# A change to a kernel

A Trainium2 kernel in raw Bass. Each change is traced through the code before it is run; then its result is given, and at the end why.

## The inputs

From the reference program:

~~~python
kernel_name = 'mk_adaln_d1_jaxref_r8_70c74a'
_drawn_inputs = setup_inputs
def setup_inputs(seed: int=0):
    np.random.seed(seed)
    _w = jnp.asarray
    def _L0_attn_setup():
        import math
        import jax, jax.numpy as jnp
        import numpy as np
        HEADS = 16
        key = jax.random.key(seed)
        k1, k2, k3, k4, k5 = jax.random.split(key, 5)
        B, S, D = (2, 256, 128)
        return {'x': jax.random.normal(k1, (B, S, D), dtype=jnp.float32), 'Wqkv': jax.random.normal(k2, (3 * D, D), dtype=jnp.float32) * (1.0 / math.sqrt(D)), 'bqkv': jax.random.normal(k3, (3 * D,), dtype=jnp.float32) * 0.02, 'Wo': jax.random.normal(k4, (D, D), dtype=jnp.float32) * (1.0 / math.sqrt(D)), 'bo': jax.random.normal(k5, (D,), dtype=jnp.float32) * 0.02}
    _L0_attn_in = _L0_attn_setup()
    def _L0_ffn_setup():
        import jax, jax.numpy as jnp
        import numpy as np
        K_TOP = 2
        key = jax.random.key(seed)
        k1, k2, k3 = jax.random.split(key, 3)
        B, S, H, E = (4, 256, 128, 8)
        hidden_states = jax.random.normal(k1, (B, S, H), dtype=jnp.float32)
        router_w = jax.random.normal(k2, (E, H), dtype=jnp.float32) * 0.02
        expert_weights = jax.random.normal(k3, (E, H, H), dtype=jnp.float32) * 0.02
        return {'hidden_states': hidden_states, 'router_w': router_w, 'expert_weights': expert_weights}
    _L0_ffn_in = _L0_ffn_setup()
    _L0_c = _w((lambda *s: np.random.randn(*s).astype(np.float32) * 0.05)(4, 128))
    _L0_wmod = _w((lambda *s: np.random.randn(*s).astype(np.float32) * 0.05)(128, 6 * 128) * 128 ** (-0.5))
    _d = {'L0_attn_x': _L0_attn_in['x'], 'L0_attn_Wqkv': _L0_attn_in['Wqkv'], 'L0_attn_bqkv': _L0_attn_in['bqkv'], 'L0_attn_Wo': _L0_attn_in['Wo'], 'L0_attn_bo': _L0_attn_in['bo'], 'L0_ffn_router_w': _L0_ffn_in['router_w'], 'L0_ffn_expert_weights': _L0_ffn_in['expert_weights'], 'L0_c': _L0_c, 'L0_wmod': _L0_wmod}
    _x0 = _d['L0_attn_x']
    _d['L0_attn_x'] = jax.random.normal(jax.random.fold_in(jax.random.key(seed), 1), (4, 1024, 128), dtype=_x0.dtype)
    del _x0
    return _d
def setup_inputs(seed=0):
    import zlib
    import numpy as np
    out = dict(_drawn_inputs(seed))
    spreads = {}
    factors = {'L0_attn_bqkv': 26.499, 'L0_attn_bo': 8.0}
    for name, (base, spread) in spreads.items():
        noise = np.random.default_rng([zlib.crc32(name.encode()), seed]).standard_normal(out[name].shape)
        drawn = base * np.exp(spread * noise) if base else spread * noise
        out[name] = jnp.asarray(drawn.astype(out[name].dtype))
    for name, factor in factors.items():
        out[name] = (out[name] * factor).astype(out[name].dtype)
    return out
~~~

## The kernel

This version passes the check below. Parts that the changes do not touch are left out, as marked.

~~~python
from contextlib import ExitStack
import concourse.bass as bass
from concourse import mybir
ALU = mybir.AluOpType
ACT = mybir.ActivationFunctionType
AX = mybir.AxisListType
F32 = mybir.dt.float32
F32R = mybir.dt.float32r
U32 = mybir.dt.uint32
I32 = mybir.dt.int32
P = 128
HEADS = 16
# ... lines 13 to 19 left out
SHIFT_ROW = 32
STACK_ROWS = 34
SETUP_CT, SETUP_SILU, SETUP_WQKV, SETUP_MOD, SETUP_COLUMNS, SETUP_ALL = 1, 4, 5, 6, 10, 11
def reached(eng, sem, count):
    if not isinstance(count, int) or count > 0:
        eng.wait_ge(sem, count)
def reached_apart(eng, sem, count, past, past_count):
    if not isinstance(count, int):
        count = eng.to_reg(count)
        eng.wait_ge(past, past_count)
    reached(eng, sem, count)
def spread(ap, axis, n):
    ap = ap.unsqueeze(axis)
    shape = list(ap.shape)
    shape[axis] = n
    return ap.broadcast_to(shape)
def adaln_block(nc, x, Wqkv, bqkv, Wo, bo, router_w, expert_w, c, wmod, out):
    B, S, D = x.shape
    hd = D // HEADS
    J = HEADS
    R = S // HEADS
    G = P // R
    T = B * S // P
    TB = S // P
    NE = router_w.shape[0]
    TOK = R * J
    KT = TOK // P
    HALF = TOK // 2
    JH = J // 2
    SCALE = float(hd) ** -0.5
    assert D == P and hd == 8 and G == 2 and HALF == 512 and T % 2 == 0
# ... lines 51 to 56 stand in the diff
            return ctx.enter_context(nc.sbuf_tensor(name, shape, dt))
        def sem(name):
            return ctx.enter_context(nc.semaphore(name))
        x_all = sb("x_all", [P, T, D])
        out_all = sb("out_all", [P, T, D])
        ident = sb("ident", [P, P])
        wqkv_in = sb("wqkv_in", [P, 3, D])
        wo_in = sb("wo_in", [P, D])
        router_in = sb("router_in", [NE, D])
# ... lines 66 to 68 left out
        bqkv_rows = sb("bqkv_rows", [P, 3 * D])
        bo_rows = sb("bo_rows", [P, D])
# ... lines 71 to 78 stand in the diff
        c_exp1 = sb("c_exp1", [P, B])
        c_sig = sb("c_sig", [P, B])
        siluT = sb("siluT", [P, B])
        mod_tab = sb("mod_tab", [P, T, 4])
        gate_flag = sb("gate_flag", [P, 2 * B])
        gate_sign = sb("gate_sign", [P, 2 * B])
# ... lines 85 to 101 stand in the diff
        rstd1 = sb("rstd1", [P, 1])
        xhat = sb("xhat", [P, D])
# ... lines 104 to 115 stand in the diff
        bounds = sb("bounds", [P, 2])
        half = sb("half", [P, 2])
# ... lines 118 to 122 left out
        key_stack = sb("key_stack", [P, 2, G, J, R], F32R)
# ... lines 124 to 126 left out
        max_neg = sb("max_neg", [P, G * KT])
        max_hi = sb("max_hi", [P, G * KT], F32R)
# ... lines 129 to 137 stand in the diff
        moments2 = sb("moments2", [P, 2])
        var_eps2 = sb("var_eps2", [P, 1])
        rstd2 = sb("rstd2", [P, 1])
        x1hat = sb("x1hat", [P, D])
        h2T = sb("h2T", [P, P])
# ... lines 143 to 165 left out
        ps_scores = ctx.enter_context(nc.psum_tensor("ps_scores", [P, G, TOK], F32))
# ... lines 167 to 181 stand in the diff
            qkT_done qk_hi_done qk_parts_done values_done
# ... lines 183 to 189 stand in the diff
            coef0_done coef1_done coef_done
            base_done mix4_done mix2_done mixed_done out_done
        """.split()
        ev = {n: sem(n) for n in names}
        scores_ready = [[sem(f"scores_ready_{k}_{g}") for g in range(G)] for k in range(KT)]
        probs_ready = [[sem(f"probs_ready_{k}_{g}") for g in range(G)] for k in range(KT)]
        pv_done = [sem(f"pv_done_{k}") for k in range(KT)]
        experts_done = [sem(f"experts_done_{k}") for k in range(2)]
        weighted_done = [sem(f"weighted_done_{k}") for k in range(2)]
# ... lines 199 to 212 stand in the diff
        def times(eng, t, n):
            return t * n if isinstance(t, int) else eng.to_reg(t * n)
# ... lines 215 to 218 left out
        def _(sp):
# ... lines 220 to 224 left out
            for h in range(2):
                sp.dma_start(bqk_cols[h * R:(h + 1) * R, 0:1], bias_parts[0, h], allow_slow_non_contiguous=True).then_inc(bias_cols_loaded, 16)
# ... lines 227 to 232 stand in the diff
                reached(sp, k_loaded, loaded_before)
# ... lines 234 to 240 left out
            def read_stacks(u1, parity, scores_before):
# ... lines 242 to 253 left out
                for h in range(2):
                    rows = q_scr[h].rearrange("a (d i) c -> (a d) (i c)", d=hd)
                    for rep in range(2):
                        p0 = h * 64 + rep * 16
                        sp.dma_start(queries[p0:p0 + 16, parity].rearrange("p i g r -> p (i g r)"),
# ... lines 259 to 270 stand in the diff
                dst = out_tiles[w] if isinstance(w, int) else out_tiles[bass.ds(w, 1)]
                if isinstance(w, int):
                    sp.dma_start(dst, src).then_inc(out_stored, 16)
# ... lines 274 to 288 stand in the diff
        def _(pool):
            g = nc.gpsimd
            g.memset(ident[:], 0.0).then_inc(ident0, 1)
# ... lines 292 to 294 left out
            for e in range(NE):
# ... lines 296 to 302 stand in the diff
            pool.wait_ge(pool_consts, 1)
            for n in range(G):
                g.memset(head_far[n * R:(n + 1) * R, n:n + 1], 0.0).then_inc(pool_consts, 1)
                pool.wait_ge(pool_consts, 2 + n)
            def rstd(u1, stats, var_eps, out_, done_in, done_var, done_out):
                reached_apart(pool, ev[done_in], u1, x_rest, 16)
                g.tensor_scalar(var_eps[:], stats[:, 1:2], EPS, 1.0, ALU.add, ALU.mult).then_inc(ev[done_var], 1)
                reached(pool, ev[done_var], u1)
                g.tensor_tensor(out_[:], var_eps[:], minus_half[:], ALU.pow).then_inc(ev[done_out], 1)
            def squares_of_tile(u1):
                reached(pool, ev["qkT_done"], u1)
                flat, src = squares[:].rearrange("p c t -> p (c t)"), qkT[:].rearrange("p c t -> p (c t)")
                g.tensor_tensor(flat, src, src, ALU.mult).then_inc(ev["squares_done"], 1)
            def bounds_of_tile(u1, parity):
# ... lines 317 to 328 left out
                g.tensor_scalar(minus_if[:], span[:], SPAN_MAX, -1.0 / SCALE, ALU.is_le, ALU.mult).then_inc(ev["bounded_done"], 1)
# ... lines 330 to 339 stand in the diff
                    p0 = 64 * h + SHIFT_ROW
                    rows = slice(p0, p0 + 2)
                    g.tensor_scalar(query_stack[rows, parity].rearrange("p i g r -> p (i g r)"),
                                    ones_col[rows, :].broadcast_to([2, JH * G * R]), shift[rows, :], row_mask[rows, :],
                                    ALU.mult, ALU.mult).then_inc(ev["shift_rows_done"], 1)
                reached_apart(pool, ev["shift_rows_done"], rows_count, x_rest, 16)
            rstd(1, moments1, var_eps1, rstd1, "moments1_done", "var1_done", "rstd1_done")
# ... lines 347 to 358 stand in the diff
                pool.wait_ge(setup_dve, SETUP_ALL)
# ... lines 360 to 369 left out
                g.tensor_tensor(dst, src, bias, ALU.add).then_inc(ev["x_gated_done"], 1)
            def mix(w, w1):
# ... lines 372 to 380 left out
                if isinstance(w, int):
                    g.tensor_tensor(out_all[:, w, :], base[:], mixed[:], ALU.add).then_inc(ev["out_done"], 1)
                else:
# ... lines 384 to 407 stand in the diff
                mix(T - 1, T)
            tiles(pool, tile, last)
        @block.scalar
# ... lines 411 to 416 stand in the diff
            def tile(t, parity, before, after):
                t1 = plus(act, t, 1)
                for k in range(KT):
                    for g in range(G):
                        reached(act, scores_ready[k][g], t1)
# ... lines 422 to 430 stand in the diff
                for _ in range(n):
# ... lines 432 to 450 left out
            def setup_columns():
                pe.wait_ge(setup_dve, SETUP_MOD)
                for chunk in range(2, 6):
# ... lines 454 to 463 stand in the diff
                                          gate_cols[:, n:n + 1].broadcast_to([P, P]), ident[:], start=True, stop=True)
                mm.then_inc(setup_pe, 1)
            def a_transpose(u1):
                reached(pe, ev["xhat_done"], u1)
                nc.tensor.transpose(ps_a[:, 0:P], xhat[:], ident[:]).then_inc(ev["xhatT_done"], 1)
            def a_project(u1):
# ... lines 470 to 478 left out
            def a_norms(u1):
                reached(pe, ev["squares_done"], u1)
                for n in range(2):
                    mm = nc.tensor.matmul(ps_a[:, n * J:(n + 1) * J], squares[:, n, :], head_sum[:, n, :], start=True, stop=True)
                mm.then_inc(ev["norms_done"], 1)
            def a_normT(u1):
                reached(pe, ev["norm_max_done"], u1)
# ... lines 486 to 492 stand in the diff
                reached(pe, k_loaded, loaded)
# ... lines 494 to 534 left out
            def weigh(t, t1, parity, k):
# ... lines 536 to 538 left out
                for g in range(G):
                    reached(pe, probs_ready[k][g], t1)
                    for h in range(2):
                        q = 32 * (2 * g + h)
                        mm = nc.tensor.matmul(ps_attn[q:q + 32, :], values[:, parity, g, k, :],
# ... lines 544 to 572 stand in the diff
                nc.tensor.matmul(ps_c[:, 1, 0:NE], h2T[:], routerT[:], start=True, stop=True).then_inc(ev["logits_done"], 1)
            def c_experts(w, w1, pair):
# ... lines 575 to 580 stand in the diff
                e0, n = pair * NE // 4, (pair % 2) * 2 * D
# ... lines 582 to 585 left out
                mm = nc.tensor.matmul(ps_c[:, pair // 2, n:n + 2 * D], h2T[:], rhs, start=True, stop=True)
                if pair % 2:
                    mm.then_inc(experts_done[pair // 2], 1)
# ... lines 589 to 595 stand in the diff
                        m_stage(t1, 1 - parity, t1)
                    for g in range(G):
                        if k < KT - 1:
                            scores(t1, parity, k + 1, g, t1)
# ... lines 600 to 648 stand in the diff
                for pair in range(4):
                    c_experts(w, T, pair)
            setup_first()
# ... lines 652 to 658 stand in the diff
            a_norm_spread(1)
# ... lines 660 to 662 left out
            a_transpose(2)
# ... lines 664 to 676 stand in the diff
            v = nc.vector
            def step(ins):
                step.n += 1
                ins.then_inc(setup_dve, 1)
                dve.wait_ge(setup_dve, step.n)
# ... lines 682 to 689 stand in the diff
                reached_apart(dve, ev["stats1_done"], u1, x_rest, 16)
                v.bn_aggr(moments1[:], stats1[:]).then_inc(ev["moments1_done"], 1)
# ... lines 692 to 697 left out
            def mod_col(u, k):
                return mod_tab[:, u, k:k + 1] if isinstance(u, int) else \
                    mod_tab[:, bass.ds(u, 1), k:k + 1].rearrange("p a k -> p (a k)")
# ... lines 701 to 728 left out
            def a_norm_top(u1):
                reached(dve, ev["normT_done"], u1)
                v.tensor_reduce(norm_top[:], ps_a[0:2 + G, 0:P], AX.X, ALU.max).then_inc(ev["norm_top_done"], 1)
                reached(dve, ev["norm_top_done"], u1)
                v.tensor_scalar(norm_diag[:], norm_mix[:], norm_top[:], None, ALU.mult).then_inc(ev["norm_diag_done"], 1)
# ... lines 734 to 740 stand in the diff
            def m_stage(u, parity, is_bounded):
                with dve.If(is_bounded == 0):
# ... lines 743 to 753 left out
                    for h in range(2):
                        rows = slice(64 * h + SHIFT_ROW, 64 * h + SHIFT_ROW + 2)
                        v.tensor_copy(query_stack[rows, parity].rearrange("p i g r -> p g i r"),
                                      ps_scores[rows, :, 0:HALF].rearrange("p g (i r) -> p g i r", r=R)).then_inc(m_taken, 1)
# ... lines 758 to 780 stand in the diff
                v.bn_aggr(moments2[:], stats2[:]).then_inc(ev["moments2_done"], 1)
            def c_x1hat(w1):
                reached(dve, ev["rstd2_done"], w1)
                reached(dve, ev["moments2_done"], w1)
                v.tensor_scalar(x1hat[:], x1[:], moments2[:, 0:1], rstd2[:], ALU.subtract, ALU.mult)\
# ... lines 786 to 792 stand in the diff
                v.max(top_logits[:], ps_c[:, 1, 0:NE]).then_inc(ev["top_logits_done"], 1)
                reached(dve, ev["top_logits_done"], w1)
                v.tensor_scalar(logits0[:], ps_c[:, 1, 0:NE], top_logits[:, 0:1], None, ALU.subtract)\
                    .then_inc(ev["logits0_done"], 1)
            def c_router_top(w1):
# ... lines 798 to 827 left out
            def c_base(w, w1):
                b = batch_of(dve, w)
                reached(dve, ev["bias_w_done"], w1)
                reached(dve, ev["out_done"], w)
                gate = gates[:, b, :] if isinstance(b, int) else gates[:, bass.ds(b, 1), :].rearrange("p a d -> p (a d)")
                v.scalar_tensor_tensor(out=base[:], in0=gate, scalar=bias_w[:], in1=x1[:], op0=ALU.mult,
                                       op1=ALU.add).then_inc(ev["base_done"], 1)
            def c_weigh(w1, n):
                reached(dve, experts_done[n], w1)
                reached(dve, ev["coef_done"], w1)
                v.tensor_tensor(weighted[:, 4 * n:4 * n + 4, :], ps_c[:, n, :].rearrange("p (e d) -> p e d", d=D),
                                spread(coef[:, 4 * n:4 * n + 4], 2, D), ALU.mult).then_inc(weighted_done[n], 1)
# ... lines 840 to 847 stand in the diff
            def tile(t, parity, before, after):
                u, u1, w = plus(dve, t, 1), plus(dve, t, 2), plus(dve, t, -1)
# ... lines 850 to 905 stand in the diff
                c_logits(T)
# ... lines 907 to 917 left out
            dve.wait_ge(setup_pe, 1)
# ... lines 919 to 932 stand in the diff
            step(v.tensor_tensor(siluT[:], cT[:], c_sig[:], ALU.mult))
# ... lines 934 to 955 left out
            for odd in range(2):
                ins = v.tensor_copy(bv[odd * R:(odd + 1) * R], bq[odd * R:(odd + 1) * R, odd, :, 2, :])
# ... lines 958 to 971 stand in the diff
            step(v.tensor_tensor(gate_size[:].rearrange("p (k b) -> p k b", k=2), gate_ps,
                                 gate_sign[:].rearrange("p (k b) -> p k b", k=2), ALU.mult))
            step(v.scalar_tensor_tensor(out=gate_cols[:], in0=gate_size[:], scalar=GATE_MIN, in1=gate_sign[:],
# ... lines 975 to 985 stand in the diff
_OUTS = [((4, 1024, 128), "float32")]
# ... lines 987 to 1004 left out
~~~

## The check

Each version is built for the chip and then run in the instruction-level simulator with its race detector on. The run must end, and the outputs must be finite and agree with the reference within bounds. A version can fail by a data race, a semaphore race, a deadlock, NaN or inf, wrong values, a read of memory that it has not written, or a refusal by the build. The simulator fills memory that was never written with NaN and refuses most reads of bytes that still belong to an earlier tile.

## Change 1, to the kernel above

~~~diff
--- before.py
+++ after.py
@@ -51,6 +51,7 @@
     x_tiles = x.rearrange("b s d -> (b s) d").rearrange("(t p) d -> p t d", p=P)
     out_tiles = out.rearrange("b s d -> (b s) d").rearrange("(t p) d -> t p d", p=P)
     k_scr = nc.dram_tensor("k_scr", [G, 2, P, R], F32, kind="Internal").ap()
+    a_scr = nc.dram_tensor("a_scr", [J, hd + 1, G, R], F32, kind="Internal").ap()
     q_scr = nc.dram_tensor("q_scr", [2, 3, P // 2, P], F32, kind="Internal").ap()
     with ExitStack() as ctx:
         def sb(name, shape, dt=F32):
@@ -71,8 +72,7 @@
         wqkT = sb("wqkT", [P, 2, D])
         wvT = sb("wvT", [P, 2, KT, hd])
         bqk_cols = sb("bqk_cols", [P, 2])
-        wo_perm = sb("wo_perm", [P, 2, R])
-        woT = sb("woT", [R, 2, D])
+        woT = sb("woT", [P, D])
         routerT = sb("routerT", [P, NE])
         cT = sb("cT", [P, B])
         c_exp = sb("c_exp", [P, B])
@@ -85,17 +85,18 @@
         gate_size = sb("gate_size", [P, 2 * B])
         gate_cols = sb("gate_cols", [P, 2 * B])
         gates = sb("gates", [P, B, D])
-        wo_gated = sb("wo_gated", [R, 2, B, D])
+        wo_gated = sb("wo_gated", [P, B, D])
         bo_gated = sb("bo_gated", [P, B, D])
         experts_gated = sb("experts_gated", [P, B, NE, D])
         bv = sb("bv", [P, KT, hd])
         expert_ids = sb("expert_ids", [P, NE])
         minus_half = sb("minus_half", [P, 1])
-        ones_rows = sb("ones_rows", [2 + G, P])
+        ones_rows = sb("ones_rows", [2 + G, P], F32R)
         ones_col = sb("ones_col", [P, 1])
         row_mask = sb("row_mask", [P, 1])
-        head_sum = sb("head_sum", [P, 2, J])
-        norm_mix = sb("norm_mix", [2 + G, 3])
+        head_rows = sb("head_rows", [P, 2, J])
+        head_sum = sb("head_sum", [P, 2, J], F32R)
+        norm_mix = sb("norm_mix", [2 + G, 4])
         stats1 = sb("stats1", [P, 6])
         moments1 = sb("moments1", [P, 2])
         var_eps1 = sb("var_eps1", [P, 1])
@@ -104,12 +105,12 @@
         hT = sb("hT", [P, P])
         qkT = sb("qkT", [P, 2, P])
         qk_parts = sb("qk_parts", [P, 2, 2, P], F32R)
-        squares = sb("squares", [P, 2, P])
+        squares = sb("squares", [P, 2, P], F32R)
         key_min = sb("key_min", [P, 1])
         head_far = sb("head_far", [P, G])
         norm_max = sb("norm_max", [P, 2 + G])
         norm_top = sb("norm_top", [2 + G, 1])
-        norm_diag = sb("norm_diag", [2 + G, 3])
+        norm_diag = sb("norm_diag", [2 + G, 4], F32R)
         norm_all = sb("norm_all", [P, 3])
         products = sb("products", [P, 2])
         bounds_cut = sb("bounds_cut", [P, 2])
@@ -129,9 +130,10 @@
         max_parts = sb("max_parts", [P, G * KT, 2])
         probs = sb("probs", [P, 2, G, TOK])
         attn = sb("attn", [P, 8, R])
-        sums_inv = sb("sums_inv", [P, 4, 4])
-        vals = sb("vals", [P, G, R])
-        valsT = sb("valsT", [R, 2, P])
+        attnT = sb("attnT", [P, P])
+        sums = sb("sums", [P, P])
+        sums_inv = sb("sums_inv", [P, P])
+        valsT = sb("valsT", [P, P])
         x_gated = sb("x_gated", [P, D])
         x1 = sb("x1", [P, D])
         stats2 = sb("stats2", [P, 6])
@@ -167,15 +169,16 @@
         ps_attn = ctx.enter_context(nc.psum_tensor("ps_attn", [P, 512], F32))
         ps_a = ctx.enter_context(nc.psum_tensor("ps_a", [P, 512], F32))
         ps_c = ctx.enter_context(nc.psum_tensor("ps_c", [P, 2, 512], F32))
-        x_first, x_rest, c_loaded, wmod_loaded, w_loaded, bqkv_loaded, small_loaded, experts_loaded = (
-            sem("x_first"), sem("x_rest"), sem("c_loaded"), sem("wmod_loaded"), sem("w_loaded"), sem("bqkv_loaded"),
+        x_first, x_early, x_rest, c_loaded, wmod_loaded, w_loaded, bqkv_loaded, small_loaded, experts_loaded = (
+            sem("x_first"), sem("x_early"), sem("x_rest"), sem("c_loaded"), sem("wmod_loaded"), sem("w_loaded"), sem("bqkv_loaded"),
             sem("small_loaded"), sem("experts_loaded"))
         bias_cols_loaded = sem("bias_cols_loaded")
         out_stored = sem("out_stored")
         k_written, q_written, k_loaded, q_loaded = sem("k_written"), sem("q_written"), sem("k_loaded"), sem("q_loaded")
+        a_written, a_loaded = sem("a_written"), sem("a_loaded")
         ident0, ident_ready, pool_consts = sem("ident0"), sem("ident_ready"), sem("pool_consts")
         dve_consts = sem("dve_consts")
-        setup_dve, setup_pe, setup_act, bv_ready, wo_permuted = sem("setup_dve"), sem("setup_pe"), sem("setup_act"), sem("bv_ready"), sem("wo_permuted")
+        setup_dve, setup_pe, setup_act, bv_ready, stack_ones = sem("setup_dve"), sem("setup_pe"), sem("setup_act"), sem("bv_ready"), sem("stack_ones")
         experts_are_gated = sem("experts_are_gated")
         names = """
             stats1_done moments1_done var1_done rstd1_done xhat_done xhatT_done hT_done qkv_ps_done
@@ -183,7 +186,7 @@
             squares_done norms_done key_min_done norm_max_done normT_done norm_top_done norm_diag_done norm_spread_done
             norm_all_done products_done bounds_cut_done bounds_done span_done sigma_done bounded_done
             shift_done shift_rows_done
-            attn_saved attnT_done sums_inv_done vals_done valsT_ps_done valsT_done attn_proj_done x_gated_done x1_done
+            attn_saved sums_inv_done valsT_done attn_proj_done x_gated_done x1_done
             stats2_done moments2_done var2_done rstd2_done x1hat_done x1hatT_done h2T_done logits_done
             top_logits_done logits0_done router_exp_done router_inv_done router_p_done top_p_done top_id_done
             top_idf_done pair_sum_done pair_eps_done pair_inv_done pair_w_done pair_pw_done bias_w_done
@@ -199,14 +202,14 @@
         M_PE, M_DVE = G * KT + 1, G * KT + 3 + 2
         m_scores, m_taken = sem("m_scores"), sem("m_taken")
         def tiles(eng, tile, last):
-            tile(0, 0, before=0, after=2)
-            tile(1, 1, before=1, after=2)
-            with eng.Fori(2, T - 2, 2) as i:
-                even = nc.s_assert_within(i, 2, T - 4, skip_runtime_bounds_check_because="i goes up by twos from 2")
-                tile(even, 0, before=2, after=2)
-                tile(even + 1, 1, before=2, after=2)
-            tile(T - 2, 0, before=2, after=1)
-            tile(T - 1, 1, before=2, after=0)
+            for t in range(4):
+                tile(t, t % 2, before=t, after=2)
+            with eng.Fori(4, T - 2, 2) as i:
+                even = nc.s_assert_within(i, 4, T - 4, skip_runtime_bounds_check_because="i goes up by twos from 4")
+                tile(even, 0, before=3, after=2)
+                tile(even + 1, 1, before=3, after=2)
+            tile(T - 2, 0, before=3, after=1)
+            tile(T - 1, 1, before=3, after=0)
             last()
         def plus(eng, t, n):
             return t + n if isinstance(t, int) else eng.snap(t + n)
@@ -227,6 +230,10 @@
             sp.dma_start(bqk_cols[:, 1:2], bqkv.rearrange("(j c d o) -> c d j o", c=3, d=hd, o=1)[1],
                          allow_slow_non_contiguous=True).then_inc(bias_cols_loaded, 16)
             sp.dma_start(bqkv_rows[:], bqkv.partition_broadcast(P)).then_inc(bqkv_loaded, 16)
+            sp.dma_start(x_all[:, 1:4, :], x_tiles[:, 1:4, :]).then_inc(x_early, 16)
+            sp.dma_start(wo_in[:], Wo).then_inc(small_loaded, 16)
+            sp.dma_start(router_in[:], router_w).then_inc(small_loaded, 16)
+            sp.dma_start(bo_rows[:], bo.partition_broadcast(P)).then_inc(small_loaded, 16)
             def write_parts(u1):
                 loaded_before = times(sp, plus(sp, u1, -1), 64)
                 reached(sp, ev["qk_parts_done"], u1)
@@ -259,12 +266,25 @@
                                      rows[8 * rep:8 * rep + 16]).then_inc(q_loaded, 16)
             write_parts(1)
             read_stacks(1, 0, None)
-            sp.dma_start(x_all[:, 1:T, :], x_tiles[:, 1:T, :]).then_inc(x_rest, 16)
-            sp.dma_start(wo_in[:], Wo).then_inc(small_loaded, 16)
-            sp.dma_start(router_in[:], router_w).then_inc(small_loaded, 16)
-            sp.dma_start(bo_rows[:], bo.partition_broadcast(P)).then_inc(small_loaded, 16)
+            write_parts(2)
+            sp.dma_start(x_all[:, 4:T, :], x_tiles[:, 4:T, :]).then_inc(x_rest, 16)
             sp.dma_start(experts_in[:], expert_w.rearrange("e h o -> h e o")).then_inc(experts_loaded, 16)
-            write_parts(2)
+            def write_attn(w1):
+                loaded_before = times(sp, plus(sp, w1, -1), 32)
+                reached(sp, ev["attn_saved"], w1)
+                reached(sp, a_loaded, loaded_before)
+                for g in range(G):
+                    for h in range(2):
+                        q = 32 * (2 * g + h)
+                        sp.dma_start(a_scr[8 * h:8 * h + 8, :, g, :].rearrange("j m r -> m j r"), attn[q:q + hd + 1]).then_inc(a_written, 16)
+            def read_attn(w1):
+                vals_before = plus(sp, w1, -1)
+                written = times(sp, w1, 64)
+                reached(sp, a_written, written)
+                reached(sp, ev["valsT_done"], vals_before)
+                rows = a_scr.rearrange("j m g r -> j m (g r)")
+                sp.dma_start(sums[:], rows[:, hd:hd + 1].broadcast_to([J, hd, P])).then_inc(a_loaded, 16)
+                sp.dma_start(attnT[:], rows[:, 0:hd]).then_inc(a_loaded, 16)
             def store(w):
                 reached(sp, ev["out_done"], plus(sp, w, 1))
                 src = out_all[:, w, :] if isinstance(w, int) else out_all[:, bass.ds(w, 1), :]
@@ -274,15 +294,21 @@
                 else:
                     sp.dma_start(dst.rearrange("t p d -> p t d"), src).then_inc(out_stored, 16)
             def tile(t, parity, before, after):
+                if before:
+                    write_attn(t)
                 if after:
                     read_stacks(plus(sp, t, 2), 1 - parity, t)
-                if (after == 2):
+                if before:
+                    read_attn(t)
+                if before == 3:
+                    store(plus(sp, t, -3))
+                if after == 2:
                     write_parts(plus(sp, t, 3))
-                if before == 2:
-                    store(plus(sp, t, -2))
             def last():
-                store(T - 2)
-                store(T - 1)
+                write_attn(T)
+                read_attn(T)
+                for w in range(T - 3, T):
+                    store(w)
             tiles(sp, tile, last)
             sp.wait_ge(out_stored, 16 * T)
         @block.gpsimd
@@ -296,7 +322,7 @@
                 g.memset(expert_ids[:, e:e + 1], float(e))
             for n in range(G):
                 g.memset(head_far[:, n:n + 1], FAR)
-            g.memset(ones_rows[:], 1.0)
+            g.memset(ones_rows[:].bitcast(F32), 1.0)
             g.memset(ones_col[:], 1.0)
             g.memset(half[:], 0.5)
             g.memset(minus_half[:], -0.5).then_inc(pool_consts, 1)
@@ -330,10 +356,12 @@
                 reached(pool, ev["sigma_done"], u1)
                 reached(pool, ev["bounded_done"], u1)
                 g.tensor_tensor(shift[:], sigma[:], minus_if[:], ALU.mult).then_inc(ev["shift_done"], 1)
-            def shift_rows_of_tile(u1, parity, scores_before, root_before):
+            def shift_rows_of_tile(u1, parity, scores_before, squares_before):
                 rows_count = times(pool, u1, 2)
-                reached_apart(pool, ev["rstd2_done"], root_before, x_rest, 16)
+                if scores_before is not None:
+                    scores_before = times(pool, scores_before, 1)
                 reached_apart(pool, ev["shift_done"], u1, x_rest, 16)
+                reached(pool, ev["squares_done"], squares_before)
                 if scores_before is not None:
                     reached(pool, scores_ready[KT - 1][G - 1], scores_before)
                 for h in range(2):
@@ -347,12 +375,8 @@
             squares_of_tile(1)
             pool.wait_ge(dve_consts, 1)
             bounds_of_tile(1, 0)
-            shift_rows_of_tile(1, 0, None, 0)
-            pool.wait_ge(x_rest, 16)
+            shift_rows_of_tile(1, 0, None, 1)
             rstd(2, moments1, var_eps1, rstd1, "moments1_done", "var1_done", "rstd1_done")
-            pool.wait_ge(small_loaded, 16 * 3)
-            g.tensor_copy(wo_perm[:].rearrange("p q (a d) -> p q a d", d=hd),
-                          wo_in[:].rearrange("p (a q d) -> p q a d", q=2, d=hd)).then_inc(wo_permuted, 1)
             squares_of_tile(2)
             def gated_experts():
                 pool.wait_ge(experts_loaded, 16)
@@ -384,24 +408,24 @@
                     g.tensor_tensor(out_all[:, bass.ds(w, 1), :], base[:].rearrange("p (a d) -> p a d", a=1),
                                     mixed[:].rearrange("p (a d) -> p a d", a=1), ALU.add).then_inc(ev["out_done"], 1)
             def tile(t, parity, before, after):
-                w, u1 = plus(pool, t, -1), plus(pool, t, 2)
+                w, u1, n1 = plus(pool, t, -1), plus(pool, t, 2), plus(pool, t, 3)
+                if after == 2:
+                    rstd(n1, moments1, var_eps1, rstd1, "moments1_done", "var1_done", "rstd1_done")
+                if before == 3:
+                    mix(plus(pool, t, -3), plus(pool, t, -2))
+                if after:
+                    bounds_of_tile(u1, 1 - parity)
+                if after == 2:
+                    squares_of_tile(n1)
+                if after:
+                    shift_rows_of_tile(u1, 1 - parity, t, n1 if after == 2 else u1)
                 if before:
                     gated_x(w, t)
-                if after == 2:
-                    rstd(plus(pool, t, 3), moments1, var_eps1, rstd1, "moments1_done", "var1_done", "rstd1_done")
-                if after:
-                    bounds_of_tile(u1, 1 - parity)
-                if before:
                     rstd(t, moments2, var_eps2, rstd2, "moments2_done", "var2_done", "rstd2_done")
-                if after:
-                    shift_rows_of_tile(u1, 1 - parity, t, t)
-                if after == 2:
-                    squares_of_tile(plus(pool, t, 3))
-                if before == 2:
-                    mix(plus(pool, t, -2), w)
-                if not before:
+                else:
                     gated_experts()
             def last():
+                mix(T - 3, T - 2)
                 gated_x(T - 1, T)
                 rstd(T, moments2, var_eps2, rstd2, "moments2_done", "var2_done", "rstd2_done")
                 mix(T - 2, T - 1)
@@ -411,6 +435,11 @@
         def _(act):
             act.wait_ge(setup_dve, SETUP_CT)
             nc.scalar.activation(c_exp[:], cT[:], ACT.Exp, scale=-1.0).then_inc(setup_act, 1)
+            act.wait_ge(pool_consts, 1)
+            for h in range(2):
+                rows = slice(64 * h + SHIFT_ROW, 64 * h + STACK_ROWS)
+                nc.scalar.activation(key_stack[rows].rearrange("p n g j r -> p (n g j r)"),
+                                     ones_col[rows, :].broadcast_to([2, 2 * TOK * G]), ACT.Copy).then_inc(stack_ones, 1)
             def router(w1):
                 reached(act, ev["logits0_done"], w1)
                 nc.scalar.activation(router_exp[:], logits0[:], ACT.Exp, accum_out=router_sum[:]).then_inc(ev["router_exp_done"], 1)
@@ -422,9 +451,12 @@
                         reached(act, pv_done[(k - 2) % KT], t if k < 2 else t1)
                         nc.scalar.activation(probs[:, k % 2, g, :], ps_scores[:, g, :], ACT.Exp, scale=SCALE)\
                             .then_inc(probs_ready[k][g], 1)
-                    if k == 6 and before:
-                        router(t)
-            tiles(act, tile, lambda: router(T))
+                    if k == 3 and before >= 2:
+                        router(plus(act, t, -1))
+            def last():
+                router(T - 1)
+                router(T)
+            tiles(act, tile, last)
         @block.tensor
         def _(pe):
             def keep_warm(n):
@@ -454,10 +486,7 @@
                     modulation(chunk)
                 pe.wait_ge(small_loaded, 16 * 3)
                 nc.tensor.transpose(ps_attn[:, P:P + NE], router_in[:], ident[0:NE, 0:NE])
-                pe.wait_ge(wo_permuted, 1)
-                for odd in range(2):
-                    mm = nc.tensor.transpose(ps_attn[0:R, (2 + odd) * P:(3 + odd) * P], wo_perm[:, odd, :], ident[:])
-                mm.then_inc(setup_pe, 1)
+                nc.tensor.transpose(ps_attn[:, 2 * P:3 * P], wo_in[:], ident[:]).then_inc(setup_pe, 1)
             def setup_gates(k):
                 for n in (2 * k, 2 * k + 1):
                     mm = nc.tensor.matmul(ps_c[:, n // B, (n % B) * D:(n % B + 1) * D],
@@ -486,7 +515,7 @@
                 nc.tensor.transpose(ps_a[0:2 + G, 0:P], norm_max[:], ident[:]).then_inc(ev["normT_done"], 1)
             def a_norm_spread(u1):
                 reached(pe, ev["norm_diag_done"], u1)
-                nc.tensor.matmul(ps_a[:, 0:3], ones_rows[:], norm_diag[:], start=True, stop=True)\
+                nc.tensor.matmul(ps_a[:, P:P + 4], ones_rows[:], norm_diag[:], start=True, stop=True)\
                     .then_inc(ev["norm_spread_done"], 1)
             def m_stage(u, parity, probs_before):
                 loaded = times(pe, plus(pe, u, 1), 64)
@@ -544,29 +573,14 @@
                                               probs[:, k % 2, g, h * HALF:(h + 1) * HALF],
                                               start=(k == 0), stop=(k == KT - 1), tile_position=(0, q))
                 mm.then_inc(pv_done[k], 1)
-            def c_attnT(w, w1):
-                reached_apart(pe, ev["attn_saved"], w1, setup_dve, SETUP_ALL)
-                for pair in range(4):
-                    mm = nc.tensor.transpose(ps_a[:, pair * P:(pair + 1) * P],
-                                             attn[:, 2 * pair:2 * pair + 2, :].rearrange("p j r -> p (j r)"), ident[:])
-                mm.then_inc(ev["attnT_done"], 1)
-            def c_valsT(w1):
-                reached_apart(pe, ev["vals_done"], w1, setup_dve, SETUP_ALL)
-                for g in range(G):
-                    mm = nc.tensor.transpose(ps_a[0:R, g * P:(g + 1) * P], vals[:, g, :], ident[:])
-                mm.then_inc(ev["valsT_ps_done"], 1)
             def c_project(w, w1):
-                reached(pe, ev["valsT_done"], w1)
-                reached(pe, weighted_done[0], w)
+                reached_apart(pe, ev["valsT_done"], w1, setup_dve, SETUP_ALL)
                 b = batch_of(pe, w)
-                for odd in range(2):
-                    rhs = wo_gated[:, odd, b, :] if isinstance(b, int) else \
-                        wo_gated[:, odd, bass.ds(b, 1), :].rearrange("p a d -> p (a d)")
-                    mm = nc.tensor.matmul(ps_c[:, 0, 0:D], valsT[:, odd, :], rhs, start=(odd == 0), stop=(odd == 1))
-                mm.then_inc(ev["attn_proj_done"], 1)
+                rhs = wo_gated[:, b, :] if isinstance(b, int) else wo_gated[:, bass.ds(b, 1), :].rearrange("p a d -> p (a d)")
+                nc.tensor.matmul(ps_a[:, P:2 * P], valsT[:], rhs, start=True, stop=True).then_inc(ev["attn_proj_done"], 1)
             def c_h2T(w1):
                 reached(pe, ev["x1hat_done"], w1)
-                nc.tensor.transpose(ps_c[:, 0, P:2 * P], x1hat[:], ident[:]).then_inc(ev["x1hatT_done"], 1)
+                nc.tensor.transpose(ps_a[:, 2 * P:3 * P], x1hat[:], ident[:]).then_inc(ev["x1hatT_done"], 1)
             def c_logits(w, w1):
                 reached(pe, ev["h2T_done"], w1)
                 reached(pe, weighted_done[1], w)
@@ -575,6 +589,7 @@
                 if pair == 0:
                     reached(pe, ev["h2T_done"], w1)
                     pe.wait_ge(experts_are_gated, 1)
+                    reached(pe, weighted_done[0], w)
                 elif pair == 2:
                     reached(pe, ev["logits0_done"], w1)
                 b = batch_of(pe, w)
@@ -589,7 +604,7 @@
             def tile(t, parity, before, after):
                 t1, u1 = plus(pe, t, 1), plus(pe, t, 2)
                 w, w2 = plus(pe, t, -1), plus(pe, t, -2)
-                front = (after == 2)
+                front = after == 2
                 n1 = plus(pe, t, 3) if front else None
                 for k in range(KT):
                     if k == KT - 1 and after:
@@ -600,49 +615,40 @@
                         elif after:
                             scores(u1, 1 - parity, 0, g, t1)
                     weigh(t, t1, parity, k)
-                    if k == 0:
-                        if before == 2:
-                            c_experts(w2, w, 2)
+                    if k == 1:
+                        if before >= 2:
+                            c_logits(w2, w)
+                            c_experts(w2, w, 0)
                         if after:
                             reached(pe, ev["values_done"], u1)
+                            a_norm_spread(u1)
+                        if front:
+                            a_transpose(n1)
+                    if k == 3:
+                        if before >= 2:
+                            c_experts(w2, w, 1)
+                        if front:
                             reached(pe, ev["norm_all_done"], u1)
-                        if before:
-                            c_attnT(w, t)
-                    if k == 1:
-                        if before == 2:
-                            c_experts(w2, w, 3)
-                        if before:
-                            c_valsT(t)
-                    if k == 2:
+                            a_project(n1)
+                    if k == 5:
+                        if before >= 2:
+                            c_experts(w2, w, 2)
+                        if front:
+                            a_norms(n1)
                         if before:
                             c_project(w, t)
-                        if front:
-                            a_transpose(n1)
-                    if k == 3 and front:
-                        a_project(n1)
-                    if k == 4 and before:
-                        c_h2T(t)
-                    if k == 5:
-                        if before:
-                            c_logits(w, t)
-                        if front:
-                            a_norms(n1)
-                    if k == 6:
-                        if before:
-                            c_experts(w, t, 0)
+                    if k == 7:
+                        if before >= 2:
+                            c_experts(w2, w, 3)
                         if front:
                             a_normT(n1)
-                    if k == 7:
                         if before:
-                            c_experts(w, t, 1)
-                        if front:
-                            a_norm_spread(n1)
+                            c_h2T(t)
             def last():
                 w = T - 1
-                c_experts(w - 1, T - 1, 2)
-                c_attnT(w, T)
-                c_experts(w - 1, T - 1, 3)
-                c_valsT(T)
+                c_logits(w - 1, T - 1)
+                for pair in range(4):
+                    c_experts(w - 1, T - 1, pair)
                 c_project(w, T)
                 c_h2T(T)
                 c_logits(w, T)
@@ -652,7 +658,7 @@
             a_transpose(1)
             pe.wait_ge(setup_dve, SETUP_WQKV)
             a_project(1)
-            pe.wait_ge(dve_consts, 1)
+            pe.wait_ge(dve_consts, 2)
             pe.wait_ge(pool_consts, 1 + G)
             a_norms(1)
             a_normT(1)
@@ -664,13 +670,13 @@
             pe.wait_ge(setup_dve, SETUP_COLUMNS)
             for pair in range(B):
                 setup_gates(pair)
+            a_project(2)
+            pe.wait_ge(stack_ones, 2)
             m_stage(0, 0, None)
             for g in range(G):
                 scores(1, 0, 0, g, None)
-            a_project(2)
             a_norms(2)
             a_normT(2)
-            a_norm_spread(2)
             tiles(pe, tile, last)
         @block.vector
         def _(dve):
@@ -682,8 +688,6 @@
             step.n = 0
             v.memset(values[:, :, :, :, hd + 1:32], 0.0)
             v.memset(values[:, :, :, :, hd:hd + 1], 1.0)
-            for h in range(2):
-                v.memset(key_stack[64 * h + SHIFT_ROW:64 * h + SHIFT_ROW + 2].rearrange("p n g j r -> p (n g j r)").bitcast(F32), 1.0)
             def a_moments(u, u1):
                 src = x_all[:, u, :] if isinstance(u, int) else x_all[:, bass.ds(u, 1), :]
                 v.bn_stats(stats1[:], src).then_inc(ev["stats1_done"], 1)
@@ -734,7 +738,7 @@
             def a_norm_all(u1):
                 reached(dve, ev["norm_spread_done"], u1)
                 reached(dve, ev["shift_done"], plus(dve, u1, -1))
-                v.tensor_copy(norm_all[:], ps_a[:, 0:3]).then_inc(ev["norm_all_done"], 1)
+                v.tensor_copy(norm_all[:], ps_a[:, P:P + 3]).then_inc(ev["norm_all_done"], 1)
             def load_bounded(u1, parity):
                 reached_apart(dve, ev["bounded_done"], u1, x_rest, 16)
                 return dve.value_load(bounded_int[0:1, parity, :], min_val=0, max_val=1)
@@ -758,23 +762,20 @@
                 with dve.Else():
                     dve.sem_inc(m_taken, M_DVE)
             def c_save(w1):
+                written_before = times(dve, plus(dve, w1, -1), 64)
                 reached(dve, pv_done[KT - 1], w1)
+                reached(dve, a_written, written_before)
                 v.tensor_copy(attn[:].rearrange("p j r -> p (j r)"), ps_attn[:]).then_inc(ev["attn_saved"], 1)
-            def c_vals(w, w1):
-                reached(dve, ev["attnT_done"], w1)
-                ps = ps_a[:].rearrange("p (j c m) -> p j c m", j=4, c=4)
-                v.reciprocal(sums_inv[:], ps[:, :, :, hd]).then_inc(ev["sums_inv_done"], 1)
+            def c_vals(w1):
+                loaded = times(dve, w1, 32)
+                reached(dve, a_loaded, loaded)
+                v.reciprocal(sums_inv[:], sums[:]).then_inc(ev["sums_inv_done"], 1)
                 reached(dve, ev["sums_inv_done"], w1)
-                v.tensor_tensor(vals[:].rearrange("p g (h j d) -> p j (g h) d", h=2, d=hd), ps[:, :, :, 0:hd],
-                                spread(sums_inv[:], 3, hd), ALU.mult).then_inc(ev["vals_done"], 1)
-            def c_valsT(w1):
-                reached(dve, ev["valsT_ps_done"], w1)
-                v.tensor_copy(valsT[:].rearrange("p o (g r) -> p g o r", g=G),
-                              ps_a[0:R, 0:G * P].rearrange("p (g o r) -> p g o r", g=G, o=2)).then_inc(ev["valsT_done"], 1)
+                v.tensor_tensor(valsT[:], attnT[:], sums_inv[:], ALU.mult).then_inc(ev["valsT_done"], 1)
             def c_x1(w1):
                 reached(dve, ev["attn_proj_done"], w1)
                 reached(dve, ev["x_gated_done"], w1)
-                v.tensor_tensor(x1[:], ps_c[:, 0, 0:D], x_gated[:], ALU.add).then_inc(ev["x1_done"], 1)
+                v.tensor_tensor(x1[:], ps_a[:, P:2 * P], x_gated[:], ALU.add).then_inc(ev["x1_done"], 1)
                 reached(dve, ev["x1_done"], w1)
                 v.bn_stats(stats2[:], x1[:]).then_inc(ev["stats2_done"], 1)
                 reached_apart(dve, ev["stats2_done"], w1, x_rest, 16)
@@ -786,7 +787,8 @@
                     .then_inc(ev["x1hat_done"], 1)
             def c_h2T(w, w1):
                 reached(dve, ev["x1hatT_done"], w1)
-                v.tensor_scalar(h2T[:], ps_c[:, 0, P:2 * P], mod_col(w, 3), mod_col(w, 2), ALU.mult, ALU.add)\
+                reached(dve, experts_done[1], w)
+                v.tensor_scalar(h2T[:], ps_a[:, 2 * P:3 * P], mod_col(w, 3), mod_col(w, 2), ALU.mult, ALU.add)\
                     .then_inc(ev["h2T_done"], 1)
             def c_logits(w1):
                 reached_apart(dve, ev["logits_done"], w1, x_rest, 16)
@@ -840,8 +842,7 @@
             def gated_weights():
                 dve.wait_ge(setup_pe, 4 + B)
                 gate1 = ps_c[:, 0, :].rearrange("p (b d) -> p b d", b=B)
-                for odd in range(2):
-                    v.tensor_tensor(wo_gated[:, odd], spread(woT[:, odd, :], 1, B), gate1[0:R], ALU.mult)
+                v.tensor_tensor(wo_gated[:], spread(woT[:], 1, B), gate1, ALU.mult)
                 v.tensor_tensor(bo_gated[:], spread(bo_rows[:], 1, B), gate1, ALU.mult)
                 step(v.tensor_copy(gates[:].rearrange("p b d -> p (b d)"), ps_c[:, 1, :]))
                 assert step.n == SETUP_ALL
@@ -850,56 +851,61 @@
                 n0, n1 = plus(dve, t, 2), plus(dve, t, 3)
                 w2 = plus(dve, t, -2)
                 other = 1 - parity
-                front = (after == 2)
+                front = after == 2
+                if isinstance(t, int) and t == 2:
+                    dve.wait_ge(x_rest, 16)
                 if before:
                     c_save(t)
                 if after:
-                    a_norm_all(u1)
                     a_values(u1, other)
+                if before >= 2:
+                    c_h2T(w2, w)
+                if after:
+                    a_norm_top(u1)
                 if front:
                     a_moments(n0, n1)
-                if before == 2:
-                    c_router_weights(w)
-                    c_base(w2, w)
-                    c_weigh(w, 0)
-                if before:
-                    c_vals(w, t)
+                if before == 3:
+                    c_weigh(w2, 1)
                 if front:
                     a_xhat(n0, n1)
-                if before:
-                    c_valsT(t)
-                if before == 2:
-                    c_weigh(w, 1)
-                if before:
-                    c_x1(t)
+                if before >= 2:
+                    c_logits(w)
+                if after:
+                    a_norm_all(u1)
                 if front:
                     a_hT(n0, n1)
-                if before:
-                    c_x1hat(t)
+                if before >= 2:
+                    c_router_top(w)
                 if front:
                     a_qk(n1)
                 if before:
-                    c_h2T(w, t)
+                    c_vals(t)
+                if before >= 2:
+                    c_router_weights(w)
+                    c_base(w2, w)
                 if before:
-                    c_logits(t)
+                    c_x1(t)
                 if front:
                     a_norm_max(n1)
                 if after:
                     is_bounded = load_bounded(u1, other)
                     m_stage(u, other, is_bounded)
-                if front:
-                    a_norm_top(n1)
                 if before:
-                    c_router_top(t)
+                    c_x1hat(t)
+                if before >= 2:
+                    c_weigh(w, 0)
             def last():
                 w = T - 1
                 c_save(T)
+                c_h2T(w - 1, T - 1)
+                c_weigh(T - 2, 1)
+                c_logits(T - 1)
+                c_router_top(T - 1)
                 c_router_weights(T - 1)
                 c_base(T - 2, T - 1)
                 c_weigh(T - 1, 0)
-                c_vals(w, T)
-                c_valsT(T)
                 c_weigh(T - 1, 1)
+                c_vals(T)
                 c_x1(T)
                 c_x1hat(T)
                 c_h2T(w, T)
@@ -919,14 +925,17 @@
             step(v.tensor_copy(cT[:], ps_attn[:, 0:B]))
             assert step.n == SETUP_CT
             dve.wait_ge(ident_ready, 1)
-            v.tensor_reduce(head_sum[:, 0].rearrange("p (h i) -> p h i", h=2),
+            v.tensor_reduce(head_rows[:, 0].rearrange("p (h i) -> p h i", h=2),
                             ident[:].rearrange("p (h d i) -> p h i d", h=2, d=hd), AX.X, ALU.add)
-            v.tensor_reduce(head_sum[:, 1], ident[:].rearrange("p (d j) -> p j d", d=hd), AX.X, ALU.add)
+            v.tensor_reduce(head_rows[:, 1], ident[:].rearrange("p (d j) -> p j d", d=hd), AX.X, ALU.add)
             v.tensor_copy(norm_mix[:, 0:1], ident[0:2 + G, 0:1])
+            v.tensor_copy(norm_mix[:, 3:4], ident[0:2 + G, 2 + G:3 + G])
             v.tensor_scalar(norm_mix[:, 1:2], ident[0:2 + G, 1:2], SCALE * SCALE, None, ALU.mult)
             v.tensor_scalar(norm_mix[:, 2:3], ident[0:2 + G, 2:3], ident[0:2 + G, 3:4], -SCALE * SCALE, ALU.add, ALU.mult)
             v.tensor_tensor(row_mask[:], ident[:, SHIFT_ROW:SHIFT_ROW + 1], ident[:, 64 + SHIFT_ROW:65 + SHIFT_ROW], ALU.add)\
                 .then_inc(dve_consts, 1)
+            dve.wait_ge(dve_consts, 1)
+            v.tensor_copy(head_sum[:], head_rows[:]).then_inc(dve_consts, 1)
             dve.wait_ge(setup_act, 1)
             step(v.tensor_scalar(c_exp1[:], c_exp[:], 1.0, None, ALU.add))
             step(v.reciprocal(c_sig[:], c_exp1[:]))
@@ -958,14 +967,14 @@
             ins.then_inc(bv_ready, 1)
             dve.wait_ge(bv_ready, 1)
             a_values(1, 0)
-            dve.wait_ge(x_rest, 16)
+            dve.wait_ge(x_early, 16)
             a_moments(1, 2)
             a_xhat(1, 2)
             dve.wait_ge(setup_pe, 4)
             save_modulation(2, 3)
             save_modulation(3, 4)
             v.tensor_copy(routerT[:], ps_attn[:, P:P + NE])
-            v.tensor_copy(woT[:].rearrange("p o d -> p (o d)"), ps_attn[0:R, 2 * P:4 * P])
+            v.tensor_copy(woT[:], ps_attn[:, 2 * P:3 * P])
             gate_ps = ps_attn[:, 0:6 * B].rearrange("p (k c b) -> p k c b", k=2, c=3)[:, :, 2, :]
             step(v.tensor_scalar(gate_flag[:].rearrange("p (k b) -> p k b", k=2), gate_ps, 0.0, 2.0, ALU.is_ge, ALU.mult))
             step(v.tensor_scalar(gate_sign[:], gate_flag[:], -1.0, None, ALU.add))
@@ -975,11 +984,10 @@
                                         op0=ALU.max, op1=ALU.mult))
             assert step.n == SETUP_COLUMNS
             a_hT(1, 2)
-            m_stage(0, 0, load_bounded(1, 0))
             gated_weights()
             a_qk(2)
+            m_stage(0, 0, load_bounded(1, 0))
             a_norm_max(2)
-            a_norm_top(2)
             tiles(dve, tile, last)
 _INS = ["L0_attn_x", "L0_attn_Wqkv", "L0_attn_bqkv", "L0_attn_Wo", "L0_attn_bo", "L0_ffn_router_w",
         "L0_ffn_expert_weights", "L0_c", "L0_wmod"]
~~~

### Trace

1. Hunks in order.
- New DRAM `a_scr` [16, 9, 2, 64].
- `wo_perm` removed; `woT` [P, D]; `wo_gated` [P, B, D].
- `ones_rows`, `head_sum`, `squares`, `norm_diag` become F32R; new `head_rows`; `norm_mix` and `norm_diag` get 4 columns.
- `vals` removed; `attnT`, `sums`, `sums_inv`, `valsT` are [P, P].
- New semaphores `x_early`, `a_written`, `a_loaded`, `stack_ones`.
- `tiles`: four peeled tiles, loop from 4, `before` up to 3.
- SP: x split into 1:4 and 4:T; `write_attn`, `read_attn`; stores lag 3.
- Pool: bitcast memset of `ones_rows`; `shift_rows_of_tile` waits; tile reordered; `wait_ge(x_rest)` and the `wo_perm` copy removed.
- ACT: writes the ones rows of `key_stack`; router one tile later.
- PE: one `wo_in` transpose; `a_norm_spread` to `ps_a[:, P:P+4]`; `c_attnT` and `c_valsT` removed; `c_project` and `c_h2T` move to `ps_a`; tile reordered.
- DVE: `key_stack` memset removed; new `c_save` and `c_vals` waits; tile and setup reordered.

2. Shapes: B=4, S=1024, R=64, G=2, T=32, KT=8, HALF=512. `ps_a` is [P, 512] fp32, one bank. The loop runs i=4..28 and covers tiles 4..29. Tiles 30 and 31 follow, so every tile runs once.

3. Does the `a_scr` round trip count correctly? `write_attn` issues 4 DMAs (64) and `read_attn` issues 2 (32). `write_attn(1)` waits `attn_saved>=1`; `loaded_before`=0 is skipped. `read_attn(1)` waits `a_written>=64`. `write_attn(2)` waits `a_loaded>=32`. `c_save(2)` waits `a_written>=64` before it overwrites `attn`. `c_vals(w1)` waits 32·w1, and `read_attn(w1+1)` waits `valsT_done>=w1`, so a later load cannot fill that count. Writes of round 2 need `attn_saved>=2`, which follows the DVE wait on 64. The last round uses 2048 and 1024. Closed.

4. Layout. The source `attn[q:q+9]` is [9, 8, 64] and the destination "m j r" is [9, 8, 64]. The pairs (g,h) cover all j and g. `attnT` partition becomes j·8+d with free (g r). That matches the plain transpose of `wo_in`. `sums` repeats row m=8 (the ones column of `values`) through a broadcast source, which the Trainium skill (DMA: Bandwidth & Descriptors) allows.

5. Are the PE and DVE accesses to `ps_a` ordered? The Trainium skill (PSUM — Partial Sum Buffer) says to guard by bank and quadrant, not by address, so the whole chain is followed. Tile t, PE then DVE:
- k1 `a_norm_spread` waits `values_done` u1 and `norm_diag_done` u1, which follow `a_values`, `c_h2T` and `a_norm_top` on DVE.
- `a_transpose(n1)` waits `xhat_done` and writes columns 0:P. DVE `a_norm_all(u1)` waits only `norm_spread_done` and `shift_done`, and reads P:P+3 of the same bank. DVE order is `a_xhat`, `c_logits`, `a_norm_all`. `xhat_done` releases the PE transpose.
- With `before>=2`, `c_logits` sits between, but it waits on `logits_done`, which PE issued before the transpose. Nothing printed makes `a_norm_all` wait `xhatT_done`.

6. Following step 5 in tile 0. DVE runs `a_values(2)`, `a_norm_top(2)`, `a_moments(2,3)`, `a_xhat(2,3)`, `a_norm_all(2)`. PE at k1 runs `a_norm_spread(2)`, then `a_transpose(3)` once `xhat_done>=3`. DVE increments `xhat_done` and goes straight to the copy `v.tensor_copy(norm_all[:], ps_a[:, P:P + 3])`, whose waits are `norm_spread_done>=2` and `shift_done>=1`. PE's write of `ps_a[:, 0:P]` is released by the same increment. Both span all 128 partitions of one bank, and no wait orders them. The move from columns 0:3 to P:P+4 makes the bytes disjoint, but the bank is the same. In the earlier version PE waited `norm_all_done` u1 at k0, ahead of every later `ps_a` write. That wait now stands at k3, after the transpose. This is an unordered same-bank pair, on every front tile.

7. Further pairs in that bank.
- k5: `a_norms(n1)` writes 0:32, then `c_project(w,t)` writes P:2P after `valsT_done`. DVE `c_x1` reads P:2P after `attn_proj_done`, by which time both writes are complete, since matmuls finish in program order. `a_norm_max` follows it. k7 `a_normT` waits `norm_max_done`. Ordered.
- k7 `c_h2T(t)` writes 2P:3P after `x1hat_done`. The next tile's `a_values(u1)` reads PSUM in lines 701 to 728, which are left out; its source is not traced.
- The next tile's `a_norm_top` comes after DVE `c_h2T`, which waits `x1hatT_done`. Ordered for tiles 2 and later. In tile 1, PE `c_h2T(1)` is at k7 and is read in tile 2. Closed.
- `a_project` targets are left out (lines 470 to 478).

8. Could a deadlock come first? Setup: PE `a_project(2)` needs `a_hT(1,2)`, which precedes `gated_weights` on DVE; `setup_gates` precedes `a_project(2)` on PE. `m_stage(0)` follows `a_qk(2)` on DVE and `a_project(2)` on PE. SP `write_parts(2)` needs `a_qk(2)`. DVE's `reached_apart` calls in setup have integer counts, so `x_rest` is not awaited before it is issued. In tile 0, Pool `rstd(3)` follows DVE `a_moments`, `bounds_of_tile(2)` follows `a_norm_all(2)`, and `squares_of_tile(3)` follows `a_qk(3)`, then PE `a_norms(3)`. DVE `load_bounded(2)` needs only the bounds. No cycle appears up to the pair of step 6.

9. Later counts. DVE `c_h2T(w2,w)` waits `experts_done[1]>=w2`: tile 3 needs 1, given by PE tile 2 k7. `c_weigh(w2,1)` in tile 3 gives `weighted_done[1]`=1, which PE `c_logits(1,2)` awaits at k1. `c_experts` pair 0 waits `weighted_done[0]>=w2`, given at the end of the prior DVE tile. Router: ACT tiles 2..31 run `router(1..30)`, and `last` adds 31 and 32. Stores: tiles 3..31 cover 0..28, and `last` covers 29..31. Consistent.

10. x loads. Tile 0 reads x tile 2 and tile 1 reads x tile 3, both under the DVE wait on `x_early`. Tile 2 reads tile 4 after `wait_ge(x_rest, 16)`. Pool `gated_x` has its waits in left-out lines 360 to 369.

11. New F32R operands. `head_sum` is written by a DVE copy after `dve_consts>=1`, and PE waits for 2. `squares` comes from a Pool `tensor_tensor`, `norm_diag` from DVE, and the `key_stack` ones from an ACT Copy on partitions 32..33 and 96..97, with PE waiting `stack_ones>=2`. `ones_rows` is set through a bitcast memset under `pool_consts`. Moving widths are 16 and 4. `norm_mix[:, 3:4]` is written from `ident[0:4, 4:5]`, which is zeros. Whether the build accepts these F32R producers, the Trainium skill does not say; a refusal is possible but unshown.

12. Weighing. The DMA round trip, the counts and the setup order close on printed lines. The open finding is step 6: PE `a_transpose(3)` writes and DVE `a_norm_all(2)` reads the single bank of `ps_a`, both freed by one event, with the guarding wait placed after the write. The missing order holds on every schedule and is met in tile 0, before any later stage. A build refusal over F32R ranks below it as merely possible. The forecast is a PSUM bank conflict reported as a data race.

Verdict before the run: it fails with a data race (chance of passing: 30 in 100).

### Result

The version failed with a data race.

~~~text
PsumBankConflict: PSUM bank conflict (core 0): PE WRITE(ps_a) and the earlier DVE READ(ps_a) both use PSUM bank 5, partitions 0-31, and nothing orders them: the earlier instruction is DVE instruction #57 and engine PE is only synchronized with DVE instructions through #56.
Prior Instruction I-3572 : DVE TensorTensor wait:S[qkv_ps_done]>=2 out=[dt.float32@values_set+512:[[1024, 128], [32, 16], [1, 8]]] in=[dt.float32@ps_a_set+384:[[512, 128], [1, 128]], dt.float32@bv_set:[[64, 128], [0, 2], [1, 64]]] op=AluOpType.add  update:S[values_done]++1
Current Instruction I-1431 :  PE Matmult wait:S[norm_max_done]>=2 out=[dt.float32@ps_a_set:[[512, 4], [1, 128]]] in=[dt.float32@ident_set:[[128, 128], [1, 128]], dt.float32@norm_max_set:[[4, 128], [1, 4]]] start_tensor_calc=True stop_tensor_calc=True is_transpose=True tile_size=(128, 32) tile_position=(0, 0)  update:S[normT_done]++1
~~~

## Trying a fix

The message sets PE's `a_normT(2)` (`norm_max_done`>=2, writes `ps_a`) against DVE #57, `a_values(2)`, which reads `ps_a` from column 384. `norm_max_done` comes from `a_norm_max(2)`, likely #56; DVE then enters tile 0 and runs `a_values` with no wait for `normT_done`. Change 1 set this off by moving `a_norm_top`, which waits for it, behind `a_values`. Later tiles repeat it: PE's k7 `a_normT(n1)` and `c_h2T(t)` are both unordered with the next `a_values`. Running DVE's `c_h2T` and `a_norm_top` first supplies both waits. Step 6 names a separate pair: `a_transpose(n1)` can meet `a_norm_all(u1)`. PE must await `norm_all_done` before that transpose, so the k3 wait moves there.

~~~diff
--- before.py
+++ after.py
@@ -624,4 +624,5 @@
                             a_norm_spread(u1)
                         if front:
+                            reached(pe, ev["norm_all_done"], u1)
                             a_transpose(n1)
                     if k == 3:
@@ -629,5 +630,4 @@
                             c_experts(w2, w, 1)
                         if front:
-                            reached(pe, ev["norm_all_done"], u1)
                             a_project(n1)
                     if k == 5:
@@ -857,10 +857,9 @@
                 if before:
                     c_save(t)
-                if after:
-                    a_values(u1, other)
                 if before >= 2:
                     c_h2T(w2, w)
                 if after:
                     a_norm_top(u1)
+                    a_values(u1, other)
                 if front:
                     a_moments(n0, n1)
~~~

`a_values` now follows the waits on `x1hatT_done` and `normT_done`, while PE still awaits `values_done` before its next write of `ps_a`. The transpose now follows `a_norm_all`. PE has already issued the spread and logits that DVE needs before it, so the printed lines show no cycle. The new order adds no count or space. A second fault in left-out lines, such as F32R operands or semaphore order in the loop, may still show. Chance of passing: 69 in 100.

The patched version failed with a data race.

~~~text
RaceCondition: Single-core race (core 0)
WRITE(x1) without proper synchronization with prior op READ(x1) which is DVE instruction #123, but this WRITE is only synchronized with DVE instructions through #121.
Prior Instruction I-3826 : DVE TensorScalarPtr wait:S[bias_w_done]>=1 out=[dt.float32@base_set:[[128, 128], [1, 128]]] in=[dt.float32@gates_set:[[512, 128], [1, 128]], dt.float32@bias_w_set:[[1, 128], [1, 1]], dt.float32@x1_set:[[128, 128], [1, 128]]] op0=AluOpType.mult reverse0=False op1=AluOpType.add reverse1=False apply_transpose=False is_tensor_scalar_addr=False is_scalar_tensor_tensor=True is_tensor_tensor_scan=False negate_second_output=False  update:S[base_done]++1
[cut]
~~~

### A second try, on top of the first

The first fault is gone: no bank conflict is reported, and a second fault that it hid now shows. The first try touched neither access. In tile 2, `c_base(0, 1)` is DVE #123 and reads `x1` (`bias_w_done`>=1). The conflicting write's own lines are cut; by the printed order it is `c_x1(2)`, which writes `x1` next. It waits for `attn_proj_done` and `x_gated_done`, neither of which covers #123, so DVE is synchronized only through #121. Change 1 set this off by placing `c_x1(t)` directly behind `c_base(w2, w)`; before, `c_vals` stood between them with waits on later DVE work. The repair must wait for `base_done`>=w before the write. `last` gets the same argument, T - 1, although its `c_vals` already separates the pair.

~~~diff
--- before.py
+++ after.py
@@ -773,5 +773,6 @@
                 reached(dve, ev["sums_inv_done"], w1)
                 v.tensor_tensor(valsT[:], attnT[:], sums_inv[:], ALU.mult).then_inc(ev["valsT_done"], 1)
-            def c_x1(w1):
+            def c_x1(w, w1):
+                reached(dve, ev["base_done"], w)
                 reached(dve, ev["attn_proj_done"], w1)
                 reached(dve, ev["x_gated_done"], w1)
@@ -884,5 +885,5 @@
                     c_base(w2, w)
                 if before:
-                    c_x1(t)
+                    c_x1(w, t)
                 if front:
                     a_norm_max(n1)
@@ -906,5 +907,5 @@
                 c_weigh(T - 1, 1)
                 c_vals(T)
-                c_x1(T)
+                c_x1(w, T)
                 c_x1hat(T)
                 c_h2T(w, T)
~~~

`c_base(w2, w)` raises `base_done` to w just before `c_x1(w, t)` waits for w, so the read of `x1` ends before the write. Tile 1 passes zero and skips the wait; `last` needs T - 1, which its earlier `c_base` supplies. The wait rests on earlier DVE work only, so it closes no cycle, and w is already a value. Later tiles and the loop have not yet been reached and may hide another race. Chance of passing: 66 in 100.

The patched version passed the check.

The run confirms that the three edits of the first try and the wait in `c_x1` pass together; no hunk was run alone, and nothing was run on a chip. Each fault gets a true order. Each "must" is too strong: `a_norm_all` ahead of `a_xhat`, or `c_router_weights` and `c_base` both ahead of `c_vals`, would also order its pair. Given up is the overlap of `a_transpose(n1)` with `a_norm_all(u1)`. The check reports no further fault.

## Why change 1 failed

The rule stands in the message and in the Trainium skill (PSUM — Partial Sum Buffer): two engines on one bank and quadrant at once collide even at different addresses, with status 1004 and wrong reads. A chip would be harmed whenever the two overlap. Before the change, `a_norm_top(2)` ended the DVE setup and kept the order.

The second run adds the check's rule for two compute instructions on DVE: program order alone does not put a write after an earlier read. Only the check shows this second fault; no run here shows a chip harmed by it. Before the change, the `sums_inv_done` wait in `c_vals` stood between them.

The trace in hindsight. The trace forecast the right kind of failure through a different pair: step 6's `a_transpose(3)` against `a_norm_all(2)`. That pair is unordered in the printed code and the first try orders it, but it was never run alone. The reported pair comes earlier. Step 7 left the source of `a_values` to left-out lines, although PE's wait on `values_done` before its `ps_a` write pointed there. Step 1 never listed the removed `a_norm_top(2)` and its `normT_done` wait. Step 7's "Ordered" for `a_normT` at k7 is false: `norm_max_done` covers only the earlier DVE accesses, and the next tile's `a_values` reads the bank after `c_save`, whose `pv_done[KT - 1]` is given before `a_normT`. Step 12's claim that the setup order closes holds for deadlock only. Step 9 counts across engines and never asks what orders `c_base`'s read of `x1` before the write in `c_x1`, both on DVE; the second run showed that. Step 11's doubt is settled: the build accepted the F32R operands, which the patched version keeps.

To carry over. When a call is moved out of the setup or reordered within a tile, list the waits it carried and check the next PSUM access on that engine against every other engine's pending access to the same bank and quadrant, at the seam between setup and tile 0 as well as in the steady loop. Then check, on each engine, every pair of accesses to the same bytes, at least one of them a write, that has lost the wait between them, whether or not the two are adjacent.
